# A change to a kernel

A Trainium2 kernel in raw Bass. Each change is traced through the code before it is run; then its result is given, and at the end why.

## The inputs

From the reference program:

~~~python
kernel_name = 'mk_perceiver_d2_seqx_r4_a836a7'
~~~

The reference program's inputs, by name, type and shape:

~~~text
x: float32 [4, 256, 256]
ctx_1024: float32 [4, 4096, 256]
mask_1x1xSxS2_fk1: float32 [1, 1, 256, 4096]
L0_xattn_wq: float32 [256, 256]
L0_xattn_bq: float32 [256]
L0_xattn_wk: float32 [256, 256]
L0_xattn_bk: float32 [256]
L0_xattn_wv: float32 [256, 256]
L0_xattn_bv: float32 [256]
L0_xattn_wo: float32 [256, 256]
L0_xattn_bo: float32 [256]
L0_attn_Wqk: float32 [256, 256]
L0_attn_Wv: float32 [256, 256]
L0_attn_Wo: float32 [256, 256]
L0_attn_tau: float32 [16, 1, 1]
L0_ffn_Wg: float32 [256, 8]
L0_ffn_W_in: float32 [8, 256, 1024]
L0_ffn_W_out: float32 [8, 512, 256]
L1_xattn_Wq: float32 [256, 512]
L1_xattn_Wk: float32 [256, 512]
L1_xattn_Wv: float32 [256, 512]
L1_xattn_Wo: float32 [512, 256]
L1_xattn_bo: float32 [256]
L1_attn_norm_w: float32 [256]
L1_attn_Wq: float32 [256, 256]
L1_attn_Wk: float32 [256, 128]
L1_attn_Wv: float32 [256, 128]
L1_attn_Wo: float32 [256, 256]
L1_attn_gate: float32 []
L1_attn_log_temperature: float32 []
L1_ffn_w1: float32 [1024, 256]
L1_ffn_b1: float32 [1024]
L1_ffn_w2: float32 [256, 1024]
L1_ffn_b2: float32 [256]
~~~

## The kernel

This version passes the check below. Parts that the changes do not touch are left out, as marked.

~~~python
from contextlib import ExitStack, contextmanager
import concourse.bass as bass
from concourse import mybir
F32 = mybir.dt.float32
BF16 = mybir.dt.bfloat16
U32 = mybir.dt.uint32
ALU = mybir.AluOpType
ACT = mybir.ActivationFunctionType
AX = mybir.AxisListType
P = 128
D = 256
KT = D // P
B = 4
S = 256
QT = S // P
N = B * S
NT = N // P
S2 = 4096
CH = 512
TPC = CH // P
PAIRS = S2 // CH // 2
UNITS = 16
NEG = -1.0e30
LOWEST = -3.0e38
# ... lines 25 to 30 left out
    def sem(self, name):
        self.held.append(self.stack.enter_context(self.nc.semaphore(name)))
        return self.held[-1]
# ... lines 34 to 39 left out
                def _(pool):
                    for held in self.held:
                        pool.sem_clear(held)
# ... lines 43 to 48 left out
        def _(pool):
            pool.memset(ident[:], 0.0).then_inc(cleared, 1)
            pool.memset(ones[:], 1.0).then_inc(cleared, 1)
            pool.wait_ge(cleared, 2)
            pool.affine_select(out=ident[:], in_=ident[:], compare_op=ALU.not_equal, fill=1.0, base=0,
                               pattern=[[-1, P]], channel_multiplier=1).then_inc(made, 1)
            pool.wait_ge(made, 1)
            pool.tensor_copy(identb[:], ident[:]).then_inc(made, 1)
        @block.sync
        def _(sp):
            sp.dma_start(x_rows.ap(), x_in.rearrange("b s d -> (b s) d")).then_inc(copied, 16)
            sp.wait_ge(copied, 16)
# ... lines 61 to 72 left out
        block = s.enter_context(nc.Block())
        @block.sync
        def _(sp):
            sp.dma_start(x[:], x_rows.ap().rearrange("(t p) d -> p t d", p=P)).then_inc(x_loaded, 16)
# ... lines 77 to 101 left out
        def _(pe):
            for t in range(NT):
                pe.wait_ge(normed, t + 1)
                for k in range(KT):
                    mm = pe.transpose(ps[t][:, k * P:(k + 1) * P], xn[:, t, k * P:(k + 1) * P], ident[:])
                mm.then_inc(turned, 1)
        @block.scalar
        def _(act):
            act.wait_ge(stats, 2 * NT + 1)
            act.activation(std[:], var[:], ACT.Sqrt).then_inc(root, 1)
            for t in range(NT):
                act.wait_ge(turned, t + 1)
                act.activation(xnT[:, :, t * P:(t + 1) * P],
                               ps[t][:, 0:D].rearrange("p (k n) -> p k n", k=KT), ACT.Copy).then_inc(kept, 1)
            act.wait_ge(kept, NT)
def split_queries(c, xnT, w_q, b_q, scale, HD, qs, tag, prefetch=None, q_max=None):
    nc = c.nc
    G = HD // P
    w_loaded, q_ready, q_cut, q_left, q_stored = (c.sem(tag + n) for n in
                                                  ("w_loaded", "q_ready", "q_cut", "q_left", "q_stored"))
    with ExitStack() as s:
        w = s.enter_context(nc.sbuf_tensor(tag + "w", [P, KT, HD], F32))
        bias = s.enter_context(nc.sbuf_tensor(tag + "bias", [P, G], F32))
        q = s.enter_context(nc.sbuf_tensor(tag + "q", [P, G, N], F32))
        rest = s.enter_context(nc.sbuf_tensor(tag + "rest", [P, G, N], F32))
        parts = s.enter_context(nc.sbuf_tensor(tag + "parts", [P, 3, G, N], BF16))
        ps = [s.enter_context(nc.psum_tensor(f"{tag}ps{i}", [P, 512], F32)) for i in range(8)]
        block = s.enter_context(nc.Block())
# ... lines 130 to 132 left out
        def _(sp):
            sp.dma_start(w[:], w_q.rearrange("(k p) n -> p k n", p=P)).then_inc(w_loaded, 16)
            if b_q is not None:
                sp.dma_start(bias[:], b_q.rearrange("(g p) -> p g", p=P),
                             allow_slow_non_contiguous=True).then_inc(w_loaded, 16)
            for i, part_of in enumerate((1, 3, 4)):
                sp.wait_ge(q_cut, part_of * G)
                sp.dma_start(qs.ap()[i].rearrange("(g p) n -> p g n", p=P), parts[:, i]).then_inc(q_stored, 16)
            sp.wait_ge(q_stored, 48)
        @block.tensor
        def _(pe):
            pe.wait_ge(w_loaded, loads)
            for g in range(G):
                for half in range(halves):
                    for k in range(KT):
                        mm = pe.matmul(ps[(g * halves + half) % 8][:], w[:, k, g * P:(g + 1) * P],
                                       xnT[:, k, half * 512:(half + 1) * 512], start=k == 0, stop=k == KT - 1)
                    mm.then_inc(q_ready, 1)
        @block.scalar
        def _(act):
            if prefetch is not None:
                prefetch(act)
            act.wait_ge(w_loaded, loads)
            for g in range(G):
                for half in range(halves):
                    act.wait_ge(q_ready, g * halves + half + 1)
                    act.activation(q[:, g, half * 512:(half + 1) * 512], ps[(g * halves + half) % 8][:],
                                   ACT.Identity, bias=bias[:, g:g + 1] if b_q is not None else 0.0).then_inc(q_left, 1)
# ... lines 161 to 179 left out
LAST = S2 - 2 * CH
def scale_mask(c, m, mask_in, lo, hi, short, bias_qk, bias_kq, ident, tag):
# ... lines 182 to 184 left out
    with ExitStack() as s:
        mT = s.enter_context(nc.sbuf_tensor(tag + "mT", [P, KEYS, S], F32))
        ps = [s.enter_context(nc.psum_tensor(f"{tag}ps{i}", [P, 512], F32)) for i in range(8)]
        block = s.enter_context(nc.Block())
# ... lines 189 to 196 left out
        def _(sp):
            def run():
                sp.wait_ge(scaled, QT)
                sp.dma_start(bias_qk.ap()[:, lo:hi].rearrange("(i p) k -> p i k", p=P), m[:, :, lo:hi]).then_inc(stored, 16)
                sp.wait_ge(kept, KEYS // 2)
                sp.dma_start(bias_kq.ap()[lo:hi].rearrange("(t p) q -> p t q", p=P), mT[:]).then_inc(stored, 16)
                sp.wait_ge(stored, 32)
            where_needed(sp, run)
        @block.vector
        def _(dve):
            def run():
                dve.wait_ge(mask_in, 16)
                for i in range(QT):
                    dve.tensor_scalar(m[:, i, lo:hi], m[:, i, lo:hi], -1.0e9, None, ALU.mult).then_inc(scaled, 1)
            where_needed(dve, run)
# ... lines 212 to 224 left out
        def _(act):
            def run():
                for t in range(0, KEYS, 2):
                    act.wait_ge(turned, t + 2)
                    act.activation(mT[:, t:t + 2, :], ps[t // 2 % 8][:].rearrange("p (t q) -> p t q", t=2),
                                   ACT.Copy).then_inc(kept, 1)
            where_needed(act, run)
def survey(c, m, mask_in, lead, lead_in, w_k, b_k, q_max, dh, short, ident, tag):
    nc = c.nc
    w_in, step, turned = c.sem(tag + "w_in"), c.sem(tag + "step"), c.sem(tag + "turned")
    with ExitStack() as s:
        def sb(n, shape, dt=F32):
            return s.enter_context(nc.sbuf_tensor(tag + n, shape, dt))
        wk, bk = sb("wk", [P, KT * D]), sb("bk", [1, D])
        low, part, pack, most, row, term = (sb("low", [P, 2 * QT]), sb("part", [P, B]), sb("pack", [P, 8]),
                                            sb("most", [8, 1]), sb("row", [1, 8]), sb("term", [1, 8]))
        ps = [s.enter_context(nc.psum_tensor(f"{tag}ps{i}", [P, 512], F32)) for i in range(2)]
        block = s.enter_context(nc.Block())
        @block.sync
        def _(sp):
            sp.dma_start(wk[:].rearrange("p (k n) -> p k n", k=KT), w_k.rearrange("(k p) n -> p k n", p=P)).then_inc(w_in, 16)
            sp.dma_start(bk[:], b_k.rearrange("(a n) -> a n", a=1)).then_inc(w_in, 16)
        @block.tensor
        def _(pe):
            pe.wait_ge(step, 4)
            pe.transpose(ps[0][0:8, 0:P], pack[:], ident[:]).then_inc(turned, 1)
            pe.wait_ge(step, 5)
            pe.transpose(ps[1][0:1, 0:8], most[:], ident[0:8, 0:8]).then_inc(turned, 1)
# ... lines 253 to 292 left out
def cross_attention(c, H, ctx, w_k, b_k, w_v, qs, k_rows, v_rows, o_rows, sum_rows, bias_qk, bias_kq, short,
# ... lines 294 to 297 left out
    dh = 16 if small else 64
    HD = H * dh
    G = HD // P
    VW = dh + 1 if small else dh
    HV = H * VW
    VU = G
    TPV = TPC // VU
    UM = H * QT
    SETS = H * TPC // 4
    HS = 4 if small else 2
    TS = 4 // HS
    SLOT_K, SLOT_Q = (0, 0, 1, 1, 0, 2), (0, 1, 0, 1, 2, 0)
    KQ = 6 * dh if small else P
    STEPS = "tkkvv" if small else "tkkvkvkvv"
    ACT_STEPS = "kksvsv" if small else "kksvskvskvsv"
    POOL_STEPS = "rrtt" if small else "rrttrtrt"
    NPARTS = 3 if small else 2
    ND = 6 if small else 4
    NDQ = 6 if small else 8
    NDO = 1 if small else 2
    ONE, M0, S0 = 16, 2 * UM, 2 * SETS
    def sem(n):
        return c.sem(tag + n)
    w_loaded, ones_set, ones_put = sem("w_loaded"), sem("ones_set"), sem("ones_put")
    ctx_in, q_in, max_in, o_out, k_out = sem("ctx_in"), sem("q_in"), sem("max_in"), sem("o_out"), sem("k_out")
    bias_in, v_out, v_in, biasT_in = ([sem(f"{n}{u}") for u in range(2)] for n in
                                      ("bias_in", "v_out", "v_in", "biasT_in"))
    keys_in = [[sem(f"keys_in{u}{half}") for half in range(2)] for u in range(2)]
    ctx_turned, ctxT_kept = sem("ctx_turned"), sem("ctxT_kept")
    k_made, k_kept, k_half, k_rest, k_cut2, k_cut3 = (sem(n) for n in
                                                      ("k_made", "k_kept", "k_half", "k_rest", "k_cut2", "k_cut3"))
    v_made, v_kept = sem("v_made"), sem("v_kept")
    scored, reduced, folded, best_reset = sem("scored"), sem("reduced"), sem("folded"), sem("best_reset")
    negated, max_turned, max_cut, acc_reset = sem("negated"), sem("max_turned"), sem("max_cut"), sem("acc_reset")
    out_reset, set_scored, biased, probs, used = (sem(n) for n in ("out_reset", "set_scored", "biased", "probs", "used"))
    summed, sums_made, o_kept = sem("summed"), sem("sums_made"), sem("o_kept")
    LOADS = 32 if b_k is None else 48
    def choose(eng, run):
        if short is None:
# ... lines 337 to 345 stand in the diff
        eng.sem_inc(settled[n], 1)
    with ExitStack() as s:
        def sb(n, shape, dt=F32):
            return s.enter_context(nc.sbuf_tensor(tag + n, shape, dt))
        keys = sb("keys", [P, PAIRS, 2 * UNITS, CH], BF16)
        query = sb("query", [P, H if small else 3 * H, S], BF16)
        ctx_sb = sb("ctx_sb", [P, TPC, D])
        ctxT = sb("ctxT", [P, KT, CH])
        work = sb("work", [P, 4096])
        value = [sb(f"value{u}", [P, TPC, HV]) for u in range(2)]
        v_stage = [sb(f"v_stage{u}", [P, TPV, H, VW]) for u in range(2)]
        wk, wv = sb("wk", [P, KT, HD]), sb("wv", [P, KT, HD])
        bk = sb("bk", [P, G])
        best, best_c, neg = sb("best", [P, UM]), sb("best_c", [P, UM]), sb("neg", [P, UM])
        neg_rest, neg_parts = sb("neg_rest", [UM, P]), sb("neg_parts", [UM, 3, P], BF16)
        if masked:
            bias = [sb(f"bias{u}", [P, QT, CH]) for u in range(2)]
            biasT = [sb(f"biasT{u}", [P, TPC, S]) for u in range(2)]
            junk = [sb(f"junk{u}", [P, CH], BF16) for u in range(2)]
# ... lines 365 to 367 left out
        kf = [work[:, g * CH:(g + 1) * CH] for g in range(2)]
        rest = [work[:, (2 + g) * CH:(3 + g) * CH] for g in range(2)]
        kparts = work[:, 2048:4096].bitcast(BF16)[:, 0:NPARTS * G * CH].rearrange("p (i g n) -> p i g n", i=NPARTS, g=G)
        out_sb = value[0][:].rearrange("p t c -> p (t c)")[:, 0:1024]
        sum_sb = None if small else value[0][:].rearrange("p t c -> p (t c)")[:, 1024:2048]
        slot = [work[:, i * 1024:(i + 1) * 1024] for i in range(4)]
        bank = [s.enter_context(nc.psum_tensor(f"{tag}bank{i}", [P, 512], F32)) for i in range(4)]
        duo = [s.enter_context(nc.psum_tensor(f"{tag}duo{i}", [P, 1024], F32)) for i in range(2)]
        quad = [duo[i // 2][:, i % 2 * 512:i % 2 * 512 + 512] for i in range(4)]
        block = s.enter_context(nc.Block())
        @block.sync
        def _(sp):
            sp.dma_start(wk[:], w_k.rearrange("(k p) n -> p k n", p=P)).then_inc(w_loaded, 16)
# ... lines 381 to 389 left out
            def run(lo):
# ... lines 391 to 399 left out
                with sp.Fori(0, B) as b:
# ... lines 401 to 422 left out
                    def store_chunk(p, u):
# ... lines 424 to 429 left out
                        def store_keys(half):
# ... lines 431 to 442 left out
                            else:
                                for part in range(2):
                                    for odd in range(2):
                                        to, at = dh * (1 - odd), u * UNITS + half * 8 + 2 * odd + part
                                        sp.dma_start(keys[to:to + dh, bass.ds(p, 1), at:u * UNITS + half * 8 + 8:4, :]
                                                     .rearrange("d p h n -> d (p h) n"),
                                                     kparts[dh * odd:dh * odd + dh, part, gs]).then_inc(keys_in[u][half], 16)
# ... lines 450 to 465 left out
                    sp.wait_ge(max_cut, b * 4 + 4)
                    for i in range(3):
                        row = query[KQ + i:KQ + i + 1] if small else shift[i:i + 1]
                        sp.dma_start(row.rearrange("o h (i q) -> o (h i) q", i=QT), neg_parts[:, i, :]).then_inc(max_in, 16)
                    for i in range(2):
                        sp.wait_ge(v_out[i], b * (CHUNKS * VU * 8) + (CHUNKS * VU * 8 + ONE))
                    sp.wait_ge(o_out, b * (NDO * 16) + ONE)
                    settle(sp, "sp")
                    with sp.Fori(lo, PAIRS) as p:
                        n = b * CHUNKS + (p - lo) * 2
                        for u in range(2):
                            sp.wait_ge(used, n * SETS + (u * SETS - SETS + S0))
                            rows = bass.ds(b * S2 + p * 2 * CH + u * CH, CH)
                            sp.dma_start(value[u][:], v_rows.ap()[rows, :].rearrange("(t k) c -> k t c", k=P)).then_inc(v_in[u], 16)
                            if masked:
                                sp.dma_start(biasT[u][:], bias_kq.ap()[bass.ds(p * 2 * CH + u * CH, CH), :]
                                             .rearrange("(t k) q -> k t q", k=P)).then_inc(biasT_in[u], 16)
                    sp.wait_ge(o_kept, b + 1 + ONE)
# ... lines 484 to 491 stand in the diff
                pool.memset(work[96:128, 0:2048].bitcast(BF16), 1.0).then_inc(ones_set, 1)
                for u in range(2):
                    pool.wait_ge(ones_set, u + 1)
                    pool.memset(v_stage[u][:], 1.0).then_inc(ones_set, 1)
            else:
                pool.memset(onesb[:], 1.0).then_inc(ones_set, 1)
                pool.wait_ge(ones_set, 1)
                pool.memset(shift[:], 0.0).then_inc(ones_set, 1)
            pool.sem_inc(k_rest, ONE)
            def run(lo):
                PAIRS_RUN = PAIRS - lo
                CHUNKS = 2 * PAIRS_RUN
                with pool.Fori(0, B) as b:
                    pool.wait_ge(ctx_turned, b * CHUNKS + ONE)
                    pool.dma_start(ctx_sb[:], ctx[bass.ds(b, 1), lo * 2 * CH:lo * 2 * CH + CH, :]
                                   .rearrange("b (t k) c -> k (b t) c", k=P)).then_inc(first_in, 16)
                    if not small:
                        pool.wait_ge(o_kept, b + ONE)
# ... lines 510 to 513 left out
                    with pool.Fori(lo, PAIRS) as p:
                        for u in range(2):
                            m = (b * CHUNKS + (p - lo) * 2) * G + u * G
                            def finished(before):
                                step, g = before
                                if not small and step == "r":
                                    pool.wait_ge(k_rest, m + (g + 1 + ONE))
                                elif not small:
                                    pool.wait_ge(k_cut3, m + (g + 1))
                            def first_rest(g):
                                pool.wait_ge(k_kept, m + (g + 1 + ONE))
# ... lines 525 to 734 left out
                    def make_keys(p, u, g):
                        n = counted(p)
                        pe.wait_ge(ctxT_kept, n + (u + 1))
                        pe.wait_ge(k_kept, n * G + (u * G + g - 1 + ONE))
                        for k in range(KT):
                            mm = pe.matmul(bank[2 + g % 2][:], wk[:, k, g * P:(g + 1) * P], ctxT[:, k, :],
                                           start=k == 0, stop=k == KT - 1)
                        mm.then_inc(k_made, 1)
# ... lines 743 to 851 left out
def project_heads(c, H, o_rows, sum_rows, b_v, w_o, b_o, x_rows, ones, tag):
# ... lines 853 to 859 left out
    with ExitStack() as s:
        def sb(n, shape, dt=F32):
            return s.enter_context(nc.sbuf_tensor(tag + n, shape, dt))
# ... lines 863 to 873 left out
        ps = [s.enter_context(nc.psum_tensor(f"{tag}ps{i}", [P, 512], F32)) for i in range(8)]
        block = s.enter_context(nc.Block())
# ... lines 876 to 907 left out
        def _(pe):
# ... lines 909 to 915 left out
            for t in range(NT):
                pe.wait_ge(normed, 2 * (t // QT) + 2)
                if small and t == 0:
                    pe.wait_ge(inverted, 2 * B)
                for g in range(4):
                    at = g * S + t % QT * P
# ... lines 922 to 924 left out
        def _(dve):
# ... lines 926 to 932 left out
            for i in range(2 * B):
                cols = slice(i % 2 * 512, i % 2 * 512 + 512)
                dve.wait_ge(inverted, i + 1)
                if small:
                    dve.tensor_tensor(inv[:, i // 2, cols], inv[:, i // 2, cols], o[:, i // 2, cols],
                                      ALU.mult).then_inc(inverted, 1)
                    dve.wait_ge(inverted, 2 * B + i + 1)
                    for g in range(i % 2 * 2, i % 2 * 2 + 2):
                        ins = dve.tensor_scalar(on[:, i // 2, g * S:(g + 1) * S], inv[:, i // 2, g * S:(g + 1) * S],
                                                bv[:, g:g + 1], None, ALU.add)
                    ins.then_inc(normed, 1)
                else:
                    dve.tensor_tensor(on[:, i // 2, cols], inv[:, i // 2, cols], o[:, i // 2, cols],
                                      ALU.mult).then_inc(normed, 1)
            dve.wait_ge(x_in, 16)
# ... lines 948 to 953 stand in the diff
    w_in, picks, tau_col = c.sem(tag + "w_in"), c.sem(tag + "picks"), c.sem(tag + "tau_col")
    qk_made, qk_kept, v_made, v_kept = (c.sem(tag + n) for n in ("qk_made", "qk_kept", "v_made", "v_kept"))
    gram_made, step, norms, exped, mixed, mix_kept = (c.sem(tag + n) for n in
                                                     ("gram_made", "step", "norms", "exped", "mixed", "mix_kept"))
    x_in, projected, added, stored = (c.sem(tag + n) for n in ("x_in", "projected", "added", "stored"))
    GB = B * KT
    with ExitStack() as s:
        def sb(n, shape, dt=F32):
            return s.enter_context(nc.sbuf_tensor(tag + n, shape, dt))
        wqk, wv, wo = sb("wqk", [P, KT, D]), sb("wv", [P, KT, D]), sb("wo", [P, KT, D])
        tau_sb = sb("tau_sb", [16, 1])
        pick = sb("pick", [16, D])
        tau_c = sb("tau_c", [P, KT])
        same = sb("same", [P, P])
        off = sb("off", [P, P])
# ... lines 969 to 976 left out
        ps = [s.enter_context(nc.psum_tensor(f"{tag}ps{i}", [P, 512], F32)) for i in range(8)]
        block = s.enter_context(nc.Block())
        @block.sync
        def _(sp):
            for w, src in ((wqk, w_qk), (wv, w_v), (wo, w_o)):
                sp.dma_start(w[:], src.rearrange("(k p) n -> p k n", p=P)).then_inc(w_in, 16)
            sp.dma_start(tau_sb[:], tau.rearrange("h a b -> h (a b)")).then_inc(w_in, 16)
            sp.dma_start(x[:], x_rows.ap().rearrange("(t p) d -> p t d", p=P)).then_inc(x_in, 16)
            sp.wait_ge(added, NT)
            sp.dma_start(x_rows.ap().rearrange("(t p) d -> p t d", p=P), x[:]).then_inc(stored, 16)
            sp.wait_ge(stored, 16)
        @block.gpsimd
        def _(pool):
            pool.memset(pick[:], 1.0).then_inc(picks, 1)
            pool.wait_ge(picks, 1)
            pool.affine_select(out=pick[:], in_=pick[:], compare_op=ALU.is_ge, fill=0.0, base=0,
                               pattern=[[1, D]], channel_multiplier=-DH).then_inc(picks, 1)
            pool.wait_ge(picks, 2)
            pool.affine_select(out=pick[:], in_=pick[:], compare_op=ALU.is_ge, fill=0.0, base=DH - 1,
                               pattern=[[-1, D]], channel_multiplier=DH).then_inc(picks, 1)
# ... lines 997 to 1109 left out
    w_in, built, logits, step, exped, counted = (c.sem(tag + n) for n in
                                                 ("w_in", "built", "logits", "step", "exped", "counted"))
    with ExitStack() as s:
        def sb(n, shape, dt=F32):
            return s.enter_context(nc.sbuf_tensor(tag + n, shape, dt))
# ... lines 1115 to 1125 left out
        g2, den, rden, part = sb("g2", [P, 2, NT]), sb("den", [P, NT]), sb("rden", [P, NT]), sb("part", [P, 2, NT, E])
        ps = [s.enter_context(nc.psum_tensor(f"{tag}ps{i}", [P, 512], F32)) for i in range(2)]
        block = s.enter_context(nc.Block())
        @block.sync
        def _(sp):
            sp.dma_start(wg[:], w_g.rearrange("(k p) n -> p k n", p=P)).then_inc(w_in, 16)
        @block.gpsimd
        def _(pool):
            pool.memset(upto[:], 1.0).then_inc(built, 1)
            pool.memset(onesb[:], 1.0).then_inc(built, 1)
            for e in range(E):
                pool.memset(iota[:, e:e + 1], float(e)).then_inc(built, 1)
            pool.wait_ge(built, 2 + E)
            pool.affine_select(out=upto[:], in_=upto[:], compare_op=ALU.is_ge, fill=0.0, base=0,
                               pattern=[[1, P]], channel_multiplier=-1).then_inc(built, 1)
# ... lines 1141 to 1156 left out
        def _(act):
            act.wait_ge(step, 3)
            act.activation(pr[:], lg[:], ACT.Exp).then_inc(exped, 1)
# ... lines 1160 to 1223 left out
    ONE = 16
    x_in, w_loaded, hidden, gelued, gated, out_made, added, stored = (
        c.sem(tag + n) for n in ("x_in", "w_loaded", "hidden", "gelued", "gated", "out_made", "added", "stored"))
    win_in, wout_in = ([c.sem(f"{tag}{n}{u}") for u in range(2)] for n in ("win_in", "wout_in"))
    with ExitStack() as s:
        def sb(n, shape, dt=F32):
            return s.enter_context(nc.sbuf_tensor(tag + n, shape, dt))
# ... lines 1231 to 1236 left out
        block = s.enter_context(nc.Block())
# ... lines 1238 to 1279 left out
        def _(act):
            with act.Fori(0, E // 2) as e:
                for i in range(2 * HIDS):
                    act.wait_ge(hidden, e * (2 * HIDS) + (i + 1))
                    act.wait_ge(gated, e * (2 * HIDS) + (i - 1 + ONE))
                    act.activation(ga[i % 2][:], ps[2 * (i % 2)][:], ACT.Gelu).then_inc(gelued, 1)
# ... lines 1286 to 1319 left out
    H, KV, DH = 4, 2, 64
    NQK = (H + KV) * DH
    w_in, x_in, step, rooted, spread, scaled = (c.sem(tag + n) for n in
                                               ("w_in", "x_in", "step", "rooted", "spread", "scaled"))
    masks, qkv_made, qkv_kept, turned, kept = (c.sem(tag + n) for n in ("masks", "qkv_made", "qkv_kept", "turned", "kept"))
    scored, masked, maxed, exped, p_turned, p_kept = (c.sem(tag + n) for n in
                                                     ("scored", "masked", "maxed", "exped", "p_turned", "p_kept"))
    mixed, o_normed, o_turned, o_kept, projected, blended, added, stored = (
        c.sem(tag + n) for n in ("mixed", "o_normed", "o_turned", "o_kept", "projected", "blended", "added", "stored"))
    with ExitStack() as s:
        def sb(n, shape, dt=F32):
            return s.enter_context(nc.sbuf_tensor(tag + n, shape, dt))
# ... lines 1332 to 1343 left out
        top, bias, total, inv = (sb(n, [P, NT, H]) for n in ("top", "bias", "total", "inv"))
# ... lines 1345 to 1348 left out
        duo = [s.enter_context(nc.psum_tensor(f"{tag}duo{i}", [P, 1024], F32)) for i in range(3)]
        mixp = s.enter_context(nc.psum_tensor(tag + "mixp", [P, 512], F32))
        outp = s.enter_context(nc.psum_tensor(tag + "outp", [P, 512], F32))
        block = s.enter_context(nc.Block())
# ... lines 1353 to 1370 left out
        def _(pool):
            pool.memset(cmask[:], 0.0).then_inc(masks, 1)
            pool.wait_ge(masks, 1)
            for i in range(QT):
                pool.affine_select(out=cmask[:, i, :], in_=cmask[:, i, :], compare_op=ALU.is_ge, fill=NEG, base=i * P,
                                   pattern=[[-1, S]], channel_multiplier=1).then_inc(masks, 1)
# ... lines 1377 to 1542 left out
    w_in, x_in, wstep, summed, step, rooted = (c.sem(tag + n) for n in ("w_in", "x_in", "wstep", "summed", "step", "rooted"))
# ... lines 1544 to 1546 left out
    h_turned, h_kept, down_made, added, stored, hstep, biased = (
        c.sem(tag + n) for n in ("h_turned", "h_kept", "down_made", "added", "stored", "hstep", "biased"))
    with ExitStack() as s:
        def sb(n, shape, dt=F32):
            return s.enter_context(nc.sbuf_tensor(tag + n, shape, dt))
# ... lines 1552 to 1561 left out
        junk = [sb(f"junk{i}", [P, F]) for i in range(2)]
# ... lines 1563 to 1570 left out
        block = s.enter_context(nc.Block())
# ... lines 1572 to 1752 left out
def perceiver(nc, a, out, stages=range(1, 7)):
    with ExitStack() as stack:
# ... lines 1755 to 1757 left out
        o_rows = nc.dram_tensor("o_rows", [B, P, 1024], F32, kind="Internal")
        sum_rows = nc.dram_tensor("sum_rows", [B, P, 1024], F32, kind="Internal")
        q0 = nc.dram_tensor("q0", [3, 256, N], BF16, kind="Internal")
        q1 = nc.dram_tensor("q1", [3, 512, N], BF16, kind="Internal")
        k0 = nc.dram_tensor("k0", [2, 3, 256, CH], BF16, kind="Internal")
        v0 = nc.dram_tensor("v0", [B * S2, 16 * 17], F32, kind="Internal")
        v1 = nc.dram_tensor("v1", [B * S2, 8 * 64], F32, kind="Internal")
        bias_qk = nc.dram_tensor("bias_qk", [S, S2], F32, kind="Internal")
        bias_kq = nc.dram_tensor("bias_kq", [S2, S], F32, kind="Internal")
        ident = stack.enter_context(nc.sbuf_tensor("ident", [P, P], F32))
# ... lines 1768 to 1771 left out
        def normed(s, tag):
            xn = s.enter_context(nc.sbuf_tensor(tag + "xn", [P, NT, D], F32))
            xnT = s.enter_context(nc.sbuf_tensor(tag + "xnT", [P, KT, N], F32))
            layer_norm(c, x_rows, xn, xnT, ident, tag)
            return xn, xnT
        if 1 in stages:
            with c.stage():
                short = stack.enter_context(nc.sbuf_tensor("short", [1, 1], mybir.dt.int32))
                with ExitStack() as s:
                    mask_in, lead_in = c.sem("mask_in"), [c.sem(f"lead_in{b}") for b in range(B)]
                    m = s.enter_context(nc.sbuf_tensor("m", [P, QT, S2], F32))
                    lead = [s.enter_context(nc.sbuf_tensor(f"lead{b}", [P, LAST // P * D], F32)) for b in range(B)]
                    q_max = s.enter_context(nc.sbuf_tensor("q_max", [P, 1], F32))
                    def prefetch(act):
                        act.dma_start(m[:], a["mask_1x1xSxS2_fk1"][0, 0].rearrange("(i p) k -> p i k", p=P)).then_inc(mask_in, 16)
                        for b in range(B):
                            act.dma_start(lead[b][:], a["ctx_1024"][b, 0:LAST].rearrange("(p t) c -> p (t c)", p=P)
                                          ).then_inc(lead_in[b], 16)
                    with ExitStack() as t:
                        _, xnT = normed(t, "n0_")
                        split_queries(c, xnT, a["L0_xattn_wq"], a["L0_xattn_bq"], 0.25, 256, q0, "q0_", prefetch, q_max[:])
# ... lines 1793 to 1798 stand in the diff
        if 2 in stages:
            with c.stage(), ExitStack() as s:
                _, xnT = normed(s, "n1_")
                channel_attention(c, xnT, a["L0_attn_Wqk"], a["L0_attn_Wv"], a["L0_attn_Wo"], a["L0_attn_tau"], x_rows,
                                  ident, ones, "ch_")
        if 3 in stages:
            with c.stage(), ExitStack() as s:
                _, xnT = normed(s, "n2_")
                gate = s.enter_context(nc.sbuf_tensor("gate", [P, NT, 8], F32))
                onesb = s.enter_context(nc.sbuf_tensor("onesb", [P, P], BF16))
                route(c, xnT, a["L0_ffn_Wg"], gate, ones, onesb, "r_")
                experts(c, xnT, gate, a["L0_ffn_W_in"], a["L0_ffn_W_out"], x_rows, "e_")
        if 4 in stages:
            with c.stage():
                with ExitStack() as s:
                    _, xnT = normed(s, "n3_")
                    split_queries(c, xnT, a["L1_xattn_Wq"], None, 0.125, 512, q1, "q1_")
                cross_attention(c, 8, a["ctx_1024"], a["L1_xattn_Wk"], None, a["L1_xattn_Wv"], q1, None, v1, o_rows,
# ... lines 1817 to 1849 left out
~~~

## The check

Each version is built for the chip and then run in the instruction-level simulator with its race detector on. The run must end, and the outputs must be finite and agree with the reference within bounds. A version can fail by a data race, a semaphore race, a deadlock, NaN or inf, wrong values, a read of memory that it has not written, or a refusal by the build. The simulator fills memory that was never written with NaN and refuses most reads of bytes that still belong to an earlier tile. The race detector takes semaphore waits and drains, with what follows from them, as order. Queue order serves between TensorE's matmuls and transposes, except in the row-tile case below; on another engine it does not order a compute instruction's write after an earlier compute instruction's read, whatever the distance. It also counts as data races, when nothing orders them, two engines on one PSUM bank and 32-partition quadrant, reads included; two matmuls from different row tiles of one tiling mode into one bank and quadrant; and two Pool instructions in which different Q7 cores both read or both write the same 16 partitions, the cores being counted from each operand's start partition. A wait on an engine's compute instruction covers its earlier compute instructions. Most reads of SBUF or PSUM bytes last written under another tensor's name are refused, padding included.

## Change 1, to the kernel above

~~~diff
--- before.py
+++ after.py
@@ -337,9 +337,7 @@
             run(0)
         else:
             last_only = eng.value_load(short[0:1, 0:1], min_val=0, max_val=1)
-            with eng.If(last_only == 1):
-                run(PAIRS - 1)
-            with eng.Else():
+            with eng.If(last_only == 0):
                 run(0)
     settled = {n: sem("settled_" + n) for n in ("sp", "dve", "pe", "pool")}
     def settle(eng, n):
@@ -484,8 +482,8 @@
                     sp.dma_start(o_rows.ap()[bass.ds(b, 1)].rearrange("b p n -> (b p) n"), out_sb).then_inc(o_out, 16)
                     if not small:
                         sp.dma_start(sum_rows.ap()[bass.ds(b, 1)].rearrange("b p n -> (b p) n"), sum_sb).then_inc(o_out, 16)
+                sp.wait_ge(o_out, B * NDO * 16 + ONE)
             choose(sp, run)
-            sp.wait_ge(o_out, B * NDO * 16 + ONE)
         @block.gpsimd
         def _(pool):
             if small:
@@ -948,6 +946,342 @@
             for t in range(NT):
                 dve.wait_ge(projected, t + 1)
                 dve.tensor_tensor(x[:, t, :], ps[t][:, 0:D], x[:, t, :], ALU.add).then_inc(added, 1)
+def short_attention(c, ctx, w_k, b_k, w_v, qs, k_rows, v_rows, o_rows, bias_qk, bias_kq, short, ident, tag):
+    nc = c.nc
+    H, dh = 16, 16
+    HD = H * dh
+    G = HD // P
+    VW = dh + 1
+    HV = H * VW
+    VU = 2
+    TPV = TPC // VU
+    UM = H * QT
+    SETS = H * TPC // 4
+    SLOT_K, SLOT_Q = (0, 0, 1, 1, 0, 2), (0, 1, 0, 1, 2, 0)
+    KQ = 6 * dh
+    ND = 6
+    STEPS, ACT_STEPS = "tkkvv", "kksvsv"
+    EARLY, GAP = 3, 2
+    ONE, M0, S0 = 16, 2 * UM, 2 * SETS
+    def sem(n):
+        return c.sem(tag + n)
+    w_loaded, ones_set, ones_put, bias_in = sem("w_loaded"), sem("ones_set"), sem("ones_put"), sem("bias_in")
+    ctx_in, q_in, max_in, o_out, biasT_in = (sem(n) for n in ("ctx_in", "q_in", "max_in", "o_out", "biasT_in"))
+    v_out, v_in = ([sem(f"{n}{u}") for u in range(2)] for n in ("v_out", "v_in"))
+    keys_in = [[sem(f"keys_in{u}{half}") for half in range(2)] for u in range(2)]
+    ctx_turned, ctxT_kept, k_out = sem("ctx_turned"), sem("ctxT_kept"), sem("k_out")
+    k_made, k_kept, k_rest, k_cut2, k_cut3 = (sem(n) for n in ("k_made", "k_kept", "k_rest", "k_cut2", "k_cut3"))
+    v_made, v_kept, scored, reduced, folded = (sem(n) for n in ("v_made", "v_kept", "scored", "reduced", "folded"))
+    max_turned, max_cut, out_reset, set_scored = (sem(n) for n in ("max_turned", "max_cut", "out_reset", "set_scored"))
+    biased, probs, used, o_kept = (sem(n) for n in ("biased", "probs", "used", "o_kept"))
+    settled = {n: sem("settled_" + n) for n in ("sp", "dve")}
+    def settle(eng, n):
+        eng.sem_inc(settled[n], 1)
+    def where_short(eng, run):
+        last_only = eng.value_load(short[0:1, 0:1], min_val=0, max_val=1)
+        with eng.If(last_only == 1):
+            run()
+    with ExitStack() as s:
+        def sb(n, shape, dt=F32):
+            return s.enter_context(nc.sbuf_tensor(tag + n, shape, dt))
+        keys = sb("keys", [P, B, 2 * UNITS, CH], BF16)
+        query = sb("query", [P, B, H, S], BF16)
+        room = sb("room", [P, 2 * TPC * HV])
+        ctx_sb = room[:, 0:TPC * D].rearrange("p (t c) -> p t c", t=TPC)
+        ctxT = room[:, TPC * D:2 * TPC * D].rearrange("p (k n) -> p k n", k=KT)
+        value = [room[:, u * TPC * HV:(u + 1) * TPC * HV].rearrange("p (t c) -> p t c", t=TPC) for u in range(2)]
+        work = sb("work", [P, 4096])
+        kf = [work[:, g * CH:(g + 1) * CH] for g in range(2)]
+        rest = [work[:, (2 + g) * CH:(3 + g) * CH] for g in range(2)]
+        kparts = work[:, 2048:4096].bitcast(BF16)[:, 0:3 * G * CH].rearrange("p (i g n) -> p i g n", i=3, g=G)
+        slot = [work[:, i * 1024:(i + 1) * 1024] for i in range(4)]
+        stage = sb("stage", [P, 2 * TPV * HV])
+        v_stage = [stage[:, u * TPV * HV:(u + 1) * TPV * HV].rearrange("p (t h w) -> p t h w", t=TPV, h=H) for u in range(2)]
+        out_sb = stage[:, 0:1024]
+        bias_sb = sb("bias_sb", [P, 2, 2 * CH])
+        bias = [bias_sb[:, u, :].rearrange("p (i k) -> p i k", i=QT) for u in range(2)]
+        biasT = [bias_sb[:, u, :].rearrange("p (t q) -> p t q", t=TPC) for u in range(2)]
+        wk, wv, bk = sb("wk", [P, KT, HD]), sb("wv", [P, KT, HD]), sb("bk", [P, G])
+        junk = [sb(f"junk{u}", [P, CH], BF16) for u in range(2)]
+        best = sb("best", [P, 2, UM])
+        neg = sb("neg", [P, B, UM])
+        neg_rest, neg_parts = sb("neg_rest", [P, P]), sb("neg_parts", [P, 3, P], BF16)
+        bank = [s.enter_context(nc.psum_tensor(f"{tag}bank{i}", [P, 512], F32)) for i in range(4)]
+        duo = [s.enter_context(nc.psum_tensor(f"{tag}duo{i}", [P, 1024], F32)) for i in range(2)]
+        quad = [duo[i // 2][:, i % 2 * 512:i % 2 * 512 + 512] for i in range(4)]
+        block = s.enter_context(nc.Block())
+        @block.sync
+        def _(sp):
+            def store_chunk(b, u):
+                n = b * 2 + u
+                def store_keys(half):
+                    sp.wait_ge(k_cut2, n * G + half + 1)
+                    sp.wait_ge(k_cut3, n * G + half + 1)
+                    rows = k_rows.ap()[u, :, half * P:(half + 1) * P, :]
+                    sp.dma_start(rows.rearrange("i k n -> k i n"), kparts[:, :, half]).then_inc(k_out, 16)
+                    sp.wait_ge(k_out, n * 32 + (half * 16 + 16))
+                    at = u * UNITS + half * 8
+                    for i, part in enumerate(SLOT_K):
+                        sp.dma_start(keys[i * dh:(i + 1) * dh, bass.ds(b, 1), at:at + 8, :].rearrange("d b h n -> d (b h) n"),
+                                     rows[part].rearrange("(h d) n -> d h n", d=dh)).then_inc(keys_in[u][half], 16)
+                store_keys(0)
+                store_keys(1)
+                for v in range(VU):
+                    sp.wait_ge(v_kept, n * VU + (v + 1 + ONE))
+                    rows = bass.ds(b * S2 + (LAST + u * CH + v * TPV * P), TPV * P)
+                    sp.dma_start(v_rows.ap()[rows, :].rearrange("(t k) c -> k t c", k=P),
+                                 v_stage[v % 2].rearrange("p t h w -> p t (h w)")).then_inc(v_out[v % 2], 16)
+            def run():
+                for half in range(2):
+                    sp.sem_inc(keys_in[1][half], ONE)
+                for v in range(2):
+                    sp.sem_inc(v_out[v], ONE)
+                sp.dma_start(ctx_sb, ctx[0, LAST:LAST + CH].rearrange("(t k) c -> k t c", k=P)).then_inc(ctx_in, 16)
+                sp.dma_start(wk[:], w_k.rearrange("(k p) n -> p k n", p=P)).then_inc(w_loaded, 16)
+                sp.dma_start(wv[:], w_v.rearrange("(k p) n -> p k n", p=P)).then_inc(w_loaded, 16)
+                sp.dma_start(bk[:], b_k.rearrange("(g p) -> p g", p=P), allow_slow_non_contiguous=True).then_inc(w_loaded, 16)
+                for u in range(2):
+                    sp.dma_start(bias[u], bias_qk.ap()[:, LAST + u * CH:LAST + (u + 1) * CH]
+                                 .rearrange("(i q) k -> q i k", q=P)).then_inc(bias_in, 16)
+                for b in range(B):
+                    for i, part in enumerate(SLOT_Q):
+                        sp.dma_start(query[i * dh:(i + 1) * dh, b, :, :],
+                                     qs.ap()[part, :, b * S:(b + 1) * S].rearrange("(h d) q -> d h q", d=dh)).then_inc(q_in, 16)
+                store_chunk(0, 0)
+                store_chunk(0, 1)
+                sp.wait_ge(ones_set, 3)
+                for b in range(B):
+                    for at in range(0, 2 * UNITS, 8):
+                        if b or at:
+                            sp.dma_start(keys[KQ:KQ + 3, b, at:at + 8, :], keys[KQ:KQ + 3, 0, 0:8, :]).then_inc(ones_put, 16)
+                with sp.Fori(1, B) as b:
+                    for u in range(2):
+                        store_chunk(b, u)
+                sp.wait_ge(max_cut, 4)
+                for i in range(3):
+                    sp.dma_start(query[KQ + i:KQ + i + 1].rearrange("o b h (i q) -> o (b h i) q", i=QT),
+                                 neg_parts[:, i, :]).then_inc(max_in, 16)
+                for u in range(2):
+                    sp.dma_start(biasT[u], bias_kq.ap()[LAST + u * CH:LAST + (u + 1) * CH, :]
+                                 .rearrange("(t k) q -> k t q", k=P)).then_inc(biasT_in, 16)
+                for v in range(2):
+                    sp.wait_ge(v_out[v], 2 * B * 16 + ONE)
+                with sp.Fori(0, B) as b:
+                    for u in range(2):
+                        sp.wait_ge(used, b * (2 * SETS) + (u * SETS - SETS + S0))
+                        rows = bass.ds(b * S2 + (LAST + u * CH), CH)
+                        sp.dma_start(value[u], v_rows.ap()[rows, :].rearrange("(t k) c -> k t c", k=P)).then_inc(v_in[u], 16)
+                    sp.wait_ge(o_kept, b + 1 + ONE)
+                    sp.dma_start(o_rows.ap()[bass.ds(b, 1)].rearrange("b p n -> (b p) n"), out_sb).then_inc(o_out, 16)
+                sp.wait_ge(o_out, B * 16 + ONE)
+            where_short(sp, run)
+        @block.gpsimd
+        def _(pool):
+            def run():
+                for u in range(2):
+                    pool.memset(v_stage[u], 1.0).then_inc(ones_set, 1)
+                    pool.wait_ge(ones_set, u + 1)
+                pool.memset(keys[KQ:P, 0, 0:8, :], 1.0).then_inc(ones_set, 1)
+                pool.wait_ge(ones_set, 3)
+                with pool.Fori(0, B) as b:
+                    for u in range(2):
+                        m = b * (2 * G) + u * G
+                        for g in range(G):
+                            pool.wait_ge(k_kept, m + (g + 1 + ONE))
+                            pool.tensor_tensor(rest[g], kf[g], kparts[:, 0, g], ALU.subtract).then_inc(k_rest, 1)
+                        for g in range(G):
+                            pool.wait_ge(k_cut2, m + (g + 1))
+                            pool.tensor_tensor(kparts[:, 2, g], rest[g], kparts[:, 1, g], ALU.subtract).then_inc(k_cut3, 1)
+            where_short(pool, run)
+        @block.scalar
+        def _(act):
+            def make_chunk(b, u, following):
+                n = b * 2 + u
+                act.wait_ge(ctx_turned, n + 1)
+                if following is not None:
+                    fb, fu = following
+                    act.dma_start(ctx_sb, ctx[bass.ds(fb, 1), LAST + fu * CH:LAST + (fu + 1) * CH, :]
+                                  .rearrange("b (t k) c -> k (b t) c", k=P)).then_inc(ctx_in, 16)
+                for k in range(KT):
+                    ins = act.activation(ctxT[:, k, :], bank[k][:], ACT.Copy)
+                ins.then_inc(ctxT_kept, 1)
+                for x, step in enumerate(ACT_STEPS):
+                    g = ACT_STEPS[:x].count(step)
+                    if step == "k":
+                        act.wait_ge(k_made, n * G + g + 1)
+                        act.wait_ge(k_rest, n * G + (g - 1 + ONE))
+                        act.wait_ge(keys_in[1 - u][g], b * (ND * 16) + (ND * 16 if u == 1 else ONE))
+                        act.activation(kf[g], bank[2 + g][:], ACT.Identity, bias=bk[:, g:g + 1])
+                        act.activation(kparts[:, 0, g], bank[2 + g][:], ACT.Identity, bias=bk[:, g:g + 1]).then_inc(k_kept, 1)
+                    elif step == "s":
+                        act.wait_ge(k_rest, n * G + (g + 1 + ONE))
+                        act.activation(kparts[:, 1, g], rest[g], ACT.Copy).then_inc(k_cut2, 1)
+                    else:
+                        act.wait_ge(v_made, n * VU + g + 1)
+                        act.wait_ge(v_out[g], n * 16 + ONE)
+                        act.activation(v_stage[g][:, :, :, 0:dh], bank[g][:].rearrange("p (t h w) -> p t h w", t=TPV, h=H),
+                                       ACT.Copy).then_inc(v_kept, 1)
+            def run():
+                act.sem_inc(k_kept, ONE)
+                act.sem_inc(v_kept, ONE)
+                act.sem_inc(k_rest, ONE)
+                act.sem_inc(o_out, ONE)
+                act.sem_inc(o_kept, ONE)
+                act.wait_ge(w_loaded, 48)
+                act.wait_ge(ones_set, 2)
+                with act.Fori(0, B - 1) as b:
+                    make_chunk(b, 0, (b, 1))
+                    make_chunk(b, 1, (b + 1, 0))
+                make_chunk(B - 1, 0, (B - 1, 1))
+                make_chunk(B - 1, 1, None)
+                with act.Fori(0, B) as b:
+                    for i in range(2 * SETS):
+                        act.wait_ge(biased, b * (2 * SETS) + (i + 1 + S0))
+                        act.activation(slot[i % 4], slot[i % 4], ACT.Exp).then_inc(probs, 1)
+                    act.wait_ge(used, b * (2 * SETS) + (2 * SETS + S0))
+                    act.wait_ge(o_out, b * 16 + ONE)
+                    act.activation(out_sb[:, 0:512], bank[0][:], ACT.Copy)
+                    act.activation(out_sb[:, 512:1024], bank[1][:], ACT.Copy).then_inc(o_kept, 1)
+            where_short(act, run)
+        @block.vector
+        def _(dve):
+            def run():
+                dve.sem_inc(reduced, M0)
+                dve.sem_inc(biased, S0)
+                dve.wait_ge(bias_in, 32)
+                with dve.Fori(0, B) as b:
+                    for u in range(2):
+                        n = b * (2 * UM) + u * UM
+                        for i in range(UM):
+                            dve.wait_ge(scored, n + (i + 1))
+                            dve.wait_ge(reduced, n + (i - 1 + M0))
+                            settle(dve, "dve")
+                            dve.tensor_tensor_reduce(junk[i % 2][:], quad[i % 4], bias[u][:, i % QT, :], 1.0, LOWEST,
+                                                     ALU.add, ALU.max, best[:, u, i:i + 1]).then_inc(reduced, 1)
+                    dve.wait_ge(reduced, b * (2 * UM) + (2 * UM + M0))
+                    mine = neg[:, bass.ds(b, 1), :].rearrange("p b i -> p (b i)")
+                    dve.tensor_tensor(mine, best[:, 0, :], best[:, 1, :], ALU.max).then_inc(folded, 1)
+                    dve.wait_ge(folded, b + 1)
+                dve.tensor_scalar(neg[:], neg[:], -1.0, None, ALU.mult).then_inc(folded, 1)
+                dve.wait_ge(max_turned, 1)
+                dve.tensor_copy(neg_parts[:, 0, :], quad[0][:, 0:P]).then_inc(max_cut, 1)
+                dve.wait_ge(max_cut, 1)
+                dve.tensor_tensor(neg_rest[:], quad[0][:, 0:P], neg_parts[:, 0, :], ALU.subtract).then_inc(max_cut, 1)
+                dve.wait_ge(max_cut, 2)
+                dve.tensor_copy(neg_parts[:, 1, :], neg_rest[:]).then_inc(max_cut, 1)
+                dve.wait_ge(max_cut, 3)
+                dve.tensor_tensor(neg_parts[:, 2, :], neg_rest[:], neg_parts[:, 1, :], ALU.subtract).then_inc(max_cut, 1)
+                dve.wait_ge(biasT_in, 32)
+                dve.wait_ge(v_kept, 2 * B * VU + ONE)
+                with dve.Fori(0, B) as b:
+                    for i in range(2 * SETS):
+                        u, at = i // SETS, i % SETS
+                        dve.wait_ge(set_scored, b * (2 * SETS) + (i + 1))
+                        dve.wait_ge(used, b * (2 * SETS) + (i - 3 + S0))
+                        dve.tensor_tensor(slot[i % 4].rearrange("p (h q) -> p h q", h=4),
+                                          duo[i % 2][:].rearrange("p (h q) -> p h q", h=4),
+                                          biasT[u][:, at // 4:at // 4 + 1, :].broadcast_to([P, 4, S]),
+                                          ALU.add).then_inc(biased, 1)
+                        if i == 1:
+                            dve.wait_ge(o_kept, b + ONE)
+                            settle(dve, "dve")
+                            dve.memset(bank[0][:], 0.0)
+                            dve.memset(bank[1][:], 0.0).then_inc(out_reset, 1)
+            where_short(dve, run)
+        @block.tensor
+        def _(pe):
+            def turn(b, u):
+                n = b * 2 + u
+                pe.wait_ge(ctx_in, n * 16 + 16)
+                pe.wait_ge(v_kept, n * VU + ONE)
+                for k in range(KT):
+                    for t in range(TPC):
+                        mm = pe.transpose(bank[k][:, t * P:(t + 1) * P], ctx_sb[:, t, k * P:(k + 1) * P], ident[:])
+                mm.then_inc(ctx_turned, 1)
+            def make_keys(b, u, g):
+                n = b * 2 + u
+                pe.wait_ge(ctxT_kept, n + 1)
+                pe.wait_ge(k_kept, n * G + (g - 1 + ONE))
+                for k in range(KT):
+                    mm = pe.matmul(bank[2 + g][:], wk[:, k, g * P:(g + 1) * P], ctxT[:, k, :], start=k == 0, stop=k == KT - 1)
+                mm.then_inc(k_made, 1)
+            def make_values(b, u, v):
+                for t in range(TPV):
+                    for k in range(KT):
+                        at = (v * TPV + t) * P
+                        mm = pe.matmul(bank[v][:, t * HD:(t + 1) * HD], ctxT[:, k, at:at + P], wv[:, k, :],
+                                       start=k == 0, stop=k == KT - 1)
+                mm.then_inc(v_made, 1)
+            def make(b, u, first, last):
+                for x in range(first, min(last, len(STEPS))):
+                    if STEPS[x] == "t":
+                        turn(b, u)
+                    elif STEPS[x] == "k":
+                        make_keys(b, u, STEPS[:x].count("k"))
+                    else:
+                        make_values(b, u, STEPS[:x].count("v"))
+            def score_chunk(b, u, after, later):
+                n = b * 2 + u
+                for i in range(UM):
+                    h, q = i // QT, slice(i % QT * P, i % QT * P + P)
+                    if i % (UM // 2) == 0:
+                        pe.wait_ge(keys_in[u][i // (UM // 2)], b * (ND * 16) + (ND * 16 + ONE * u))
+                    pe.wait_ge(reduced, n * UM + (i - 3 + M0))
+                    pe.matmul(quad[i % 4], query[0:KQ, bass.ds(b, 1), h, q].rearrange("k b q -> k (b q)"),
+                              keys[0:KQ, bass.ds(b, 1), u * UNITS + h, :].rearrange("k b n -> k (b n)"),
+                              start=True, stop=True).then_inc(scored, 1)
+                    if after is not None and i % GAP == 0 and i < 10 * GAP:
+                        x = EARLY + i // GAP
+                        make(*after, x, x + 1)
+                    if later is not None and i >= 10 * GAP and i % (2 * GAP) == 0:
+                        x = i // (2 * GAP) - 5
+                        make(*later, x, x + 1)
+            def score_set(b, i):
+                u, t, first = i // SETS, i % SETS // 4, i % 4 * 4
+                pe.wait_ge(biased, b * (2 * SETS) + (i - 1 + S0))
+                for x in range(4):
+                    mm = pe.matmul(duo[i % 2][:, x * S:(x + 1) * S],
+                                   keys[0:KQ + 3, bass.ds(b, 1), u * UNITS + first + x, t * P:(t + 1) * P]
+                                   .rearrange("k b n -> k (b n)"),
+                                   query[0:KQ + 3, bass.ds(b, 1), first + x, :].rearrange("k b q -> k (b q)"),
+                                   start=True, stop=True)
+                mm.then_inc(set_scored, 1)
+            def use_set(b, i):
+                u, t, group = i // SETS, i % SETS // 4, i % 4
+                if i % SETS == 0:
+                    pe.wait_ge(v_in[u], b * 16 + 16)
+                if i == 0:
+                    pe.wait_ge(out_reset, b + 1)
+                pe.wait_ge(probs, b * (2 * SETS) + (i + 1))
+                for x in range(4):
+                    h = group * 4 + x
+                    mm = pe.matmul(bank[group // 2][x * 32:x * 32 + VW, group % 2 * S:group % 2 * S + S],
+                                   value[u][:, t, h * VW:(h + 1) * VW], slot[i % 4][:, x * S:(x + 1) * S],
+                                   start=False, stop=True, skip_group_check=True)
+                mm.then_inc(used, 1)
+            def run():
+                pe.sem_inc(used, S0)
+                pe.wait_ge(w_loaded, 48)
+                make(0, 0, 0, len(STEPS))
+                make(0, 1, 0, EARLY)
+                pe.wait_ge(q_in, B * ND * 16)
+                with pe.Fori(0, B - 1) as b:
+                    score_chunk(b, 0, (b, 1), (b + 1, 0))
+                    score_chunk(b, 1, (b + 1, 0), (b + 1, 1))
+                score_chunk(B - 1, 0, (B - 1, 1), None)
+                score_chunk(B - 1, 1, None, None)
+                pe.wait_ge(folded, B + 1)
+                pe.transpose(quad[0][:, 0:P], neg[:].rearrange("p b i -> p (b i)"), ident[:]).then_inc(max_turned, 1)
+                pe.wait_ge(ones_put, (B * 4 - 1) * 16)
+                pe.wait_ge(max_in, 48)
+                with pe.Fori(0, B) as b:
+                    for i in range(2 * SETS):
+                        score_set(b, i)
+                        if i >= 2:
+                            use_set(b, i - 2)
+                    use_set(b, 2 * SETS - 2)
+                    use_set(b, 2 * SETS - 1)
+            where_short(pe, run)
 def channel_attention(c, xnT, w_qk, w_v, w_o, tau, x_rows, ident, ones, tag):
     nc = c.nc
     DH = 16
@@ -1793,6 +2127,8 @@
                     scale_mask(c, m, mask_in, LAST, S2, None, bias_qk, bias_kq, ident, "m1_")
                     survey(c, m, mask_in, lead, lead_in, a["L0_xattn_wk"], a["L0_xattn_bk"], q_max[:], 16, short, ident, "sv_")
                     scale_mask(c, m, mask_in, 0, LAST, short, bias_qk, bias_kq, ident, "m0_")
+                short_attention(c, a["ctx_1024"], a["L0_xattn_wk"], a["L0_xattn_bk"], a["L0_xattn_wv"], q0, k0, v0, o_rows,
+                                bias_qk, bias_kq, short, ident, "b0_")
                 cross_attention(c, 16, a["ctx_1024"], a["L0_xattn_wk"], a["L0_xattn_bk"], a["L0_xattn_wv"], q0, k0, v0, o_rows,
                                 None, bias_qk, bias_kq, short, first_in[0], ident, ones, "a0_")
                 project_heads(c, 16, o_rows, None, a["L0_xattn_bv"], a["L0_xattn_wo"], a["L0_xattn_bo"], x_rows, ones, "p0_")
~~~

### Trace

1. The hunks, in order.
 - `choose` in cross_attention: `If(last_only == 1): run(PAIRS - 1)` goes; only `If(last_only == 0): run(0)` stays.
 - The final SP wait on `o_out` moves into `run`.
 - New `short_attention`: new SBUF tensors (keys, query, room, work, stage, bias_sb and others), banks `bank0..3` and `duo0..1`, and a new set of semaphores.
 - One call to it is added before cross_attention, with q0, k0, v0 and o_rows.

2. `choose`. With short = 1, cross_attention runs no loop, and `o_out` would never reach B*NDO*16+ONE. The moved wait closes that. SP still issues its `w_loaded` loads above `run`. Is another wait placed outside `run`, or are the waits for preamble DMAs all inside it? Lines 381 to 422 and 525 to 734 are left out, so this stays open as a risk and not as a finding.

3. Space, bytes per partition. keys 4*32*512*2 = 131072; query 4*16*256*2 = 32768; room 2176*4 = 8704; work 16384; stage 1088*4 = 4352; bias_sb 8192; wk and wv 4096; bk 8; junk 2048; best 256; neg 512; neg_rest 512; neg_parts 768. The sum is 209672. The Trainium skill's SBUF page gives about 208 KiB usable, leaving about 3,200. `ident` takes 512; the other globals sit in lines 1768 to 1771, unseen, but a few [P, P] tiles fit. PSUM is 4 + 2*2 = 8 banks.

4. Key chunks. n = 2b+u, G = 2. ACT writes `kf[g]` after `k_rest >= n*G+g-1+16`: at n = 0 that is 15 or 16, met by ACT's own inc of 16; at n = 1, g = 0 it is 17, Pool's first rest. It also waits on `keys_in[1 - u][g]`: for u = 1, b*96+96; for u = 0, b*96+16, where SP seeded 16. That covers the previous chunk's six DMAs, issued after `k_out` reached n*32+16 or +32, so `kparts` is no longer being read. Can Pool overwrite `rest[g]` while its earlier `k_cut3` instruction reads it? Pool waits on this chunk's `k_kept`, ACT had waited on `keys_in` of the previous chunk, and SP had waited on `k_cut3` before issuing those. Ordered.

5. `k_rows[u]` is rewritten every second chunk. Its readers, the keys DMAs of chunk n-2, were awaited by ACT in chunk n-1, and SP sees ACT's later `k_cut2`. Ordered. Each b has its own slice of keys, so no score reads a slice being overwritten.

6. ctx_sb and ctxT. ACT issues the next ctx load after `ctx_turned >= n+1`, hence after the transposes have read. ACT rewrites ctxT after the next turn. Are the previous chunk's value matmuls finished by then? In score_chunk(0,0), i = 0 and 2 issue x = 3, 4 (both "v" steps of (0,1)); i = 20, 24, 28 issue t, k, k of (1,0). The turn follows them on PE, where matmuls complete in program order. Later x values give an empty range. At the end, score_chunk(3,0) makes the values of (3,1), whose t, k, k came from the b = 2 trip. Every chunk is made once.

7. Banks 0 and 1: `turn` waits `v_kept >= n*2+16`, so the older values were read; `make_values` follows `ctxT_kept`. Bank 2+g: `k_kept >= n*2+g-1+16` gives 17 at n = 1, g = 0, the matching reader. The two accumulation groups in a value bank run one after the other, so the second `start` does no harm.

8. Does PE stall forever at i = 20 of score_chunk(0,0)? It waits for ctx_in 48 and v_kept 20. ACT's chunk 1 needs v_made 3 and 4 (issued at i = 0, 2), keys_in[0] at 96 and v_out at 32, all from SP's stores of chunk 0. No cycle.

9. Maxima. The score writes quad[i%4] after `reduced >= n*32+i-3+64`, one reader back on that bank. junk[i%2] is guarded by i-1+64. `best` is rewritten only after `dve.wait_ge(folded, b + 1)`. `folded` ends at 5, and PE waits B+1 = 5 before transposing neg [128, 4*32 = 128] into quad[0]. neg_parts then has 128 rows in (b h i) order, matching the destination `o (b h i) q`. max_cut reaches 4, as SP expects.

10. Ones rows. Pool memsets keys[96:128, 0, 0:8] after waiting on ones_set 2, so the shifted core mapping meets no open write. SP copies 15 blocks; PE waits 15*16 = 240. Rows 96 to 98 of query come from `max_in` 48. All 99 rows read in score_set are written.

11. Reuse of room. value[0] covers floats 0:1088 and value[1] 1088:2176, over ctx_sb and ctxT. SP's first load follows max_cut 4 and v_out >= 144 (8*16+16), so turn, make_keys and make_values have ended. The views share one tensor name. In the loop `used >= b*32+16` for u = 0 means sets 0 to 15 of b-1 are done (the seed is 32); for u = 1, b*32+32.

12. work as slots: DVE's first write follows set_scored, hence max_in, hence SP's k_out and k_cut3 waits. out_sb overlays v_stage: ACT writes it after used, which depends on v_in, issued after the v_out waits. bias_sb becomes biasT after max_cut 4, when DVE has finished the bias reads.

13. Sets. slot[i%4] waits used i-3+32, the fourth previous use; duo waits biased i-1+32. The memset of banks 0 and 1 comes after v_kept 32 for b = 0 and o_kept b+16 later, and the first use waits out_reset. `start=False` on zeroed PSUM is right whichever way the written bits stand, as the Trainium skill's PSUM page says of a zero seed. M = 17 at partitions 0, 32, 64, 96 stays in separate quadrants; the unwritten rows hold zero.

14. Last trip: used 3*32+64 = 160 = 32+128. o_kept reaches 20, and o_out 80 is B*16+ONE. SP loads the next values only after storing, while DVE's memset waits o_kept; ACT reaches that without them. No loop of waits.

15. Weighing: no printed line yields a race, a hang or a bad read. The riskiest new access is the value load over ctx_sb and ctxT, closed by `sp.wait_ge(v_out[v], 2 * B * 16 + ONE)` after max_cut. What remains is the unseen preamble of the skipped cross_attention and the tight space. A pass is forecast.

Verdict before the run: it passes the check (chance of passing: 73 in 100).

### Result

The version passed the check.

## Why change 1 passed

A near version deadlocked:

~~~text
DeadlockException: Deadlock detected!
simulate(): machine quiescent with 5 timeline(s) still parked — deadlock:
  The program has branches, so an instruction said to be still to come may never run.
  Core 0: SP is stuck at I-8530 (UnconditionalBranch): a0_o_out (Sem178) is 16 and must be >= 80. SP I-4995 (DMACopy, kernel.py:482) would have added 16, but SP has gone past it and it hasn't run.
[cut]
~~~

From that version to this one:

~~~diff
--- before.py
+++ after.py
@@ -483,6 +483,6 @@
                     if not small:
                         sp.dma_start(sum_rows.ap()[bass.ds(b, 1)].rearrange("b p n -> (b p) n"), sum_sb).then_inc(o_out, 16)
+                sp.wait_ge(o_out, B * NDO * 16 + ONE)
             choose(sp, run)
-            sp.wait_ge(o_out, B * NDO * 16 + ONE)
         @block.gpsimd
         def _(pool):
~~~

It could most easily have broken where cross_attention's loop is skipped. With `short` equal to 1, `with eng.If(last_only == 0):` leaves out `run(0)`, and with it every store that adds to `o_out`. In this version `sp.wait_ge(o_out, B * NDO * 16 + ONE)` is the last line of `run`, so SP waits exactly when it has issued those stores.

The near version kept that wait after `choose(sp, run)`. B * NDO * 16 + ONE is 4 * 1 * 16 + 16 = 80. The message says `a0_o_out` is 16, which is the ONE seed, and that the DMACopy which "would have added 16" was gone past. That is the skipped branch, with its wait left outside. It also shows that the simulated input took the short path, so `short_attention` did the work there. The short equal to 0 path is not shown to have run.

The rule comes from the code and the message: a wait that needs increments made only inside a branch that may be skipped must stand inside that branch or one taken under the same condition, or the other path must make up the count. Inside `short_attention` the reuse of `room` for `value` holds by `sp.wait_ge(max_cut, 4)` and `sp.wait_ge(v_out[v], 2 * B * 16 + ONE)`, which is 144.

On a chip. No chip run of this version is shown, and a pass in the simulator leaves that open.

The trace in hindsight. The forecast was right. Step 2 decided it: it said `o_out` "would never reach B*NDO*16+ONE" with short equal to 1 and closed it with the moved wait, the very lines on which the near version deadlocked. The recounts agree: 209672 bytes and about 3,200 left, `used` 160, `ones_put` 240, `v_out` 144, `folded` 5. Step 2's doubt about the preamble's other waits rested on left-out lines; the pass, on an input that takes the short path, settles it in the simulator. Step 3's space doubt rested on unseen globals; the build settles it.

To carry over. When a change makes a branch skip a loop that used to run either way, list every wait outside the branch whose increments come from inside it, and check that seeds alone meet it or that it moved into the branch.
